# A change to a kernel

A Trainium2 kernel in Tile. Each change is traced through the code before it is run; then its result is given, and at the end why.

## The inputs

The reference program's inputs, by name, type and shape:

~~~text
x: float32 [4, 1024, 256]
ctx_1024: float32 [4, 77, 256]
L0_xattn_Wq: float32 [256, 1024]
L0_xattn_bq: float32 [1024]
L0_xattn_Wk: float32 [256, 1024]
L0_xattn_bk: float32 [1024]
L0_xattn_Wv: float32 [256, 1024]
L0_xattn_bv: float32 [1024]
L0_xattn_Wo: float32 [1024, 256]
L0_xattn_bo: float32 [256]
L0_xattn_gamma: float32 [256]
L0_xattn_beta: float32 [256]
L0_ffn_Wg: float32 [256, 32]
L0_ffn_W1: float32 [32, 256, 128]
L0_ffn_W2: float32 [32, 128, 256]
L0_ffn_W3: float32 [32, 256, 128]
L0_ffn_Ws1: float32 [256, 256]
L0_ffn_Ws2: float32 [256, 256]
L0_ffn_Ws3: float32 [256, 256]
~~~

## The kernel

This version passes the check below. Parts that the changes do not touch are left out, as marked.

~~~python
from contextlib import ExitStack
import concourse.bass as bass
import concourse.tile as tile
from concourse import mybir
from concourse.bass import ds
from concourse.masks import make_identity, make_upper_triangular
from concourse._compat import with_exitstack
F32 = mybir.dt.float32
I32 = mybir.dt.int32
U32 = mybir.dt.uint32
AF = mybir.ActivationFunctionType
ALU = mybir.AluOpType
AX = mybir.AxisListType
P = 128
NE = 32
# ... lines 16 to 22 stand in the diff
    tc: tile.TileContext,
    x: bass.AP,
    cx: bass.AP,
    Wq: bass.AP,
    bq: bass.AP,
    Wk: bass.AP,
    bk: bass.AP,
    Wv: bass.AP,
    bv: bass.AP,
    Wo: bass.AP,
    bo: bass.AP,
    gamma: bass.AP,
    beta: bass.AP,
    Wg: bass.AP,
    W1: bass.AP,
    W2: bass.AP,
    W3: bass.AP,
    Ws1: bass.AP,
    Ws2: bass.AP,
    Ws3: bass.AP,
    out: bass.AP,
):
    nc = tc.nc
    T, D = x.shape
    B, SK, _ = cx.shape
    HD = Wq.shape[1]
    NH, DH = 16, 64
    NM = HD // P
    KC = D // P
    TB = 512
    NB = T // TB
    NC = TB // P
    HS = Ws1.shape[1]
# ... lines 56 to 69 stand in the diff
    make_identity(nc, ident)
    tri = const.tile([P, P], F32, name="tri")
    make_upper_triangular(nc, tri, diag=False)
    ones = const.tile([P, P], F32, name="ones")
    nc.gpsimd.memset(ones, 1.0)
    tri_in = const.tile([NE, NE], F32, name="tri_in")
    make_upper_triangular(nc, tri_in, diag=True)
    neg_half = const.tile([P, NC], F32, name="neg_half")
    nc.gpsimd.memset(neg_half, -0.5)
    iota_e = const.tile([P, NE], F32, name="iota_e")
# ... lines 80 to 102 stand in the diff
    wg = late.tile([P, KC, NE], F32, name="wg")
    ws13 = late.tile([P, KC, 2, HS], F32, name="ws13")
    ws2 = late.tile([P, HS // P, D], F32, name="ws2")
    bq_s = aw.tile([P, NM], F32, name="bq_s")
    wq = aw.tile([P, KC, HD], F32, name="wq")
    wo = aw.tile([P, NM, D], F32, name="wo")
    kt = aw.tile([P, B, NM, 2 * SK], F32, name="kt")
    nc.gpsimd.memset(kt, 0.0)
    v = aw.tile([SK, B, HD], F32, name="v")
    def load(blk):
        xt = late.tile([P, NC, D], F32, tag="xt", name=f"xt_{blk}", bufs=2)
        nc.sync.dma_start(xt, x[blk * TB : (blk + 1) * TB, :].rearrange("(c p) d -> p c d", p=P))
        return xt
    with tc.tile_pool(name="prep", bufs=1) as prep:
        c_sb = prep.tile([SK, B, D], F32, name="c_sb")
        nc.sync.dma_start(c_sb, cx.rearrange("b s d -> s b d"))
        wk = prep.tile([P, KC, HD], F32, name="wk")
        nc.scalar.dma_start(wk, Wk.rearrange("(k p) f -> p k f", p=P))
        bk_s = prep.tile([P, NM], F32, name="bk_s")
        nc.scalar.dma_start(bk_s, bk)
        xt_0 = load(0)
        wv = prep.tile([P, KC, HD], F32, name="wv")
        nc.sync.dma_start(wv, Wv.rearrange("(k p) f -> p k f", p=P))
        bv_s = prep.tile([1, HD], F32, name="bv_s")
        nc.sync.dma_start(bv_s, bv)
        nc.scalar.dma_start(bo_b, bo.partition_broadcast(P))
        nc.scalar.dma_start(bq_s, bq)
        nc.scalar.dma_start(wq, Wq.rearrange("(k p) f -> p k f", p=P))
        nc.scalar.dma_start(wo, Wo.rearrange("(m p) f -> p m f", p=P))
        nc.scalar.dma_start(beta_b, beta.partition_broadcast(P))
        nc.scalar.dma_start(gamma_b, gamma.partition_broadcast(P))
        nc.scalar.dma_start(wg, Wg.rearrange("(k p) e -> p k e", p=P))
# ... lines 135 to 146 stand in the diff
            for b in range(B):
                nc.tensor.transpose(
                    pt[:, b * SK : (b + 1) * SK], c_sb[:, b, k * P : (k + 1) * P], ident[:SK, :SK]
                )
            nc.vector.tensor_copy(cT[:, k, :], pt[:, : B * SK])
        for m in range(NM):
            pk = bank(f"pk_{m}")
            for k in range(KC):
                nc.tensor.matmul(
                    pk[:, : B * SK],
                    wk[:, k, m * P : (m + 1) * P],
                    cT[:, k, :],
                    start=(k == 0),
                    stop=(k == KC - 1),
                )
            for j in range(2):
                r = slice(j * DH, (j + 1) * DH)
                nc.scalar.activation(
                    kt[r, :, m, j * SK : (j + 1) * SK],
                    pk[r, : B * SK].rearrange("p (b s) -> p b s", b=B),
                    AF.Identity,
                    bias=bk_s[r, m : m + 1],
                )
        for b in range(B):
            for h in range(2):
                cols = slice(h * 512, (h + 1) * 512)
                pv = bank(f"pv_{b}_{h}")
                for k in range(KC):
                    nc.tensor.matmul(
                        pv[:SK, :], cT[:, k, b * SK : (b + 1) * SK], wv[:, k, cols], start=(k == 0), stop=False
                    )
                nc.tensor.matmul(pv[:SK, :], ones[0:1, :SK], bv_s[:, cols], start=False, stop=True)
                nc.vector.tensor_copy(v[:, b, cols], pv[:SK, :])
    wkp = att_stack.enter_context(tc.tile_pool(name="wkp", bufs=2))
    def rstd_of(mv, eps, name):
        ve = sm.tile([P, NC], F32, tag="ve", name=f"ve_{name}")
        nc.gpsimd.tensor_scalar_add(ve, mv[:, :, 1], eps)
        rs = sm.tile([P, NC], F32, tag="rs", name=f"rs_{name}")
        nc.gpsimd.tensor_tensor(rs, ve, neg_half, ALU.pow)
        return rs
    def stats(mv, c, src, name):
        st = sm.tile([P, nc.vector.BN_STATS_DIM], F32, tag="st", name=f"st_{name}")
        nc.vector.bn_stats(st, src)
        nc.vector.bn_aggr(mv[:, c, :], st)
    def normal(dst, src, mv, rs, c):
        nc.vector.tensor_scalar(dst, src, mv[:, c, 0:1], rs[:, c : c + 1], ALU.subtract, ALU.mult)
    def means(name):
        return sm.tile([P, NC, 2], F32, tag="mv", name=f"mv_{name}", bufs=6)
    xts, qbs, qTs, QTs, mvs, probs, aTs, xns, xnTs, ohs, tops = ({} for _ in range(11))
    xts[0] = xt_0
    NT = NB * NC
    HB = 2 * P
    def norm_in(blk):
        xt = xts.pop(blk)
        mv = means(f"1_{blk}")
        for c in range(NC):
            stats(mv, c, xt[:, c, :], f"1_{blk}_{c}")
        rs = rstd_of(mv, 1e-5, f"1_{blk}")
        qb = late.tile([P, NC, D], F32, tag="qb", name=f"qb_{blk}", bufs=3)
        for c in range(NC):
            normal(qb[:, c, :], xt[:, c, :], mv, rs, c)
            nc.gpsimd.tensor_tensor(y0[blk][:, c, :], xt[:, c, :], beta_b, ALU.add)
        qbs[blk] = qb
        mvs[blk] = means(f"2_{blk}")
    def turn_in(blk):
        qb = qbs[blk]
        qT = wkp.tile([P, KC, TB], F32, tag="qT", name=f"qT_{blk}")
        for k in range(KC):
            pt = bank(f"pqT_{blk}_{k}")
            for c in range(NC):
                nc.tensor.transpose(pt[:, c * P : (c + 1) * P], qb[:, c, k * P : (k + 1) * P], ident)
            nc.vector.tensor_copy(qT[:, k, :], pt)
        for c in range(NC):
            nc.gpsimd.tensor_tensor(qb[:, c, :], qb[:, c, :], bo_b, ALU.add)
        qTs[blk] = qT
    def project(hb, ms):
        blk, o = hb // 2, hb % 2 * HB
        if ms[0] == 0:
            QTs[hb] = wkp.tile([P, NM, HB], F32, tag="QT", name=f"QT_{hb}")
        QT = QTs[hb]
        for m in ms:
            if m % 2 == 0:
                pq = bank(f"pq_{hb}_{m}")
# ... lines 230 to 235 left out
    def scores(t):
        b = t * P // (T // B)
        QT, o = QTs[t // 2], t % 2 * P
        probs[t] = []
        for g, (m0, m1) in enumerate(GROUPS):
            n = 2 * (m1 - m0)
            sc = bank(f"sc_{t}_{g}")
            for m in range(m0, m1):
                nc.tensor.matmul(
                    sc[:, (m - m0) * 2 * SK : (m - m0 + 1) * 2 * SK],
                    QT[:, m, o : o + P],
                    kt[:, b, m, :],
                    start=True,
                    stop=True,
                )
            sv = sc[:, : n * SK].rearrange("p (h s) -> p h s", s=SK)
            mx = sm.tile([P, 6], F32, tag="mx", name=f"mx_{t}_{g}")
            nc.vector.tensor_reduce(mx[:, :n], sv, AX.X, ALU.max)
            p = wkp.tile([P, 6, SK], F32, tag="p", name=f"p_{t}_{g}", bufs=7)
            nc.vector.tensor_tensor(
                p[:, :n, :], sv, mx[:, :n].unsqueeze(2).to_broadcast([P, n, SK]), ALU.subtract
            )
            nc.scalar.activation(p[:, :n, :], p[:, :n, :], AF.Exp)
            su = sm.tile([P, 6], F32, tag="su", name=f"su_{t}_{g}")
            nc.vector.tensor_reduce(su[:, :n], p[:, :n, :], AX.X, ALU.add)
            nc.vector.reciprocal(su[:, :n], su[:, :n])
            nc.gpsimd.tensor_tensor(
                p[:, :n, :], p[:, :n, :], su[:, :n].unsqueeze(2).to_broadcast([P, n, SK]), ALU.mult
            )
            probs[t].append(p)
    def attend(t):
        b = t * P // (T // B)
        pr = probs.pop(t)
        aT = wkp.tile([P, NM, P], F32, tag="aT", name=f"aT_{t}")
        aTs[t] = aT
        pTs, pas = {}, {}
        for quad in range(5):
            if quad < 4:
                pp = bank(f"pp_{t}_{quad}")
                for i in range(4):
                    h = 4 * quad + i
                    nc.tensor.transpose(pp[:SK, i * P : (i + 1) * P], pr[h // 6][:, h % 6, :], ident)
                pT = wkp.tile([SK, 4, P], F32, tag="pT", name=f"pT_{t}_{quad}", bufs=5)
                if quad % 2:
                    nc.vector.tensor_copy(pT.rearrange("s h q -> s (h q)"), pp[:SK, :])
                else:
                    nc.scalar.copy(pT.rearrange("s h q -> s (h q)"), pp[:SK, :])
                pTs[quad] = pT
            if quad > 0:
                before = quad - 1
                half = before // 2
                if before % 2 == 0:
                    pas[half] = bank(f"pa_{t}_{half}")
                for i in range(4):
                    h = 4 * before + i
                    m = h // 2 - 4 * half
                    r0 = (h % 2) * DH
                    nc.tensor.matmul(
                        pas[half][r0 : r0 + DH, m * P : (m + 1) * P],
                        v[:, b, h * DH : (h + 1) * DH],
                        pTs[before][:, i, :],
                        start=True,
                        stop=True,
                    )
                if before % 2:
                    nc.scalar.copy(aT[:, 4 * half : 4 * half + 4, :].rearrange("p m q -> p (m q)"), pas[half])
    def output(t):
        blk, c = t // NC, t % NC
        aT, qb = aTs.pop(t), qbs[blk]
        po = bank(f"po_{t}")
        for m in range(NM):
            nc.tensor.matmul(po[:, :D], aT[:, m, :], wo[:, m, :], start=(m == 0), stop=(m == NM - 1))
        nc.vector.tensor_tensor(qb[:, c, :], po[:, :D], qb[:, c, :], ALU.add)
        stats(mvs[blk], c, qb[:, c, :], f"2_{t}")
    def settle(blk):
        y, qb, mv = y0[blk], qbs.pop(blk), mvs.pop(blk)
        rs = rstd_of(mv, 1e-3, f"2_{blk}")
        mv3 = means(f"3_{blk}")
        for c in range(NC):
            normal(qb[:, c, :], qb[:, c, :], mv, rs, c)
            nc.gpsimd.tensor_tensor(qb[:, c, :], qb[:, c, :], gamma_b, ALU.mult)
# ... lines 317 to 329 stand in the diff
            for c in range(NC):
                nc.tensor.transpose(pt[:, c * P : (c + 1) * P], xn[:, c, k * P : (k + 1) * P], ident)
            nc.scalar.copy(xnT[:, k, :], pt)
        xnTs[blk] = xnT
    def choose(blk):
        nonlocal msum
        xnT = xnTs[blk]
        lg = bank(f"lg_{blk}")
        for c in range(NC):
            for k in range(KC):
                nc.tensor.matmul(
                    lg[:, c * NE : (c + 1) * NE],
                    xnT[:, k, c * P : (c + 1) * P],
                    wg[:, k, :],
                    start=(k == 0),
                    stop=(k == KC - 1),
                )
        lv = lg[:, : NC * NE].rearrange("p (c e) -> p c e", e=NE)
        mx = sm.tile([P, NC], F32, tag="rmx", name=f"rmx_{blk}", bufs=2)
        nc.vector.tensor_reduce(mx, lv, AX.X, ALU.max)
        pr = sm.tile([P, NC, NE], F32, tag="pr", name=f"pr_{blk}", bufs=2)
        nc.vector.tensor_tensor(pr, lv, mx.unsqueeze(2).to_broadcast([P, NC, NE]), ALU.subtract)
        nc.scalar.activation(pr, pr, AF.Exp)
        su = sm.tile([P, NC], F32, tag="rsu", name=f"rsu_{blk}", bufs=2)
        nc.vector.tensor_reduce(su, pr, AX.X, ALU.add)
        nc.vector.reciprocal(su, su)
        nc.vector.tensor_tensor(pr, pr, su.unsqueeze(2).to_broadcast([P, NC, NE]), ALU.mult)
        top = sm.tile([P, NC, 8], F32, tag="top", name=f"top_{blk}", bufs=2)
        ti = sm.tile([P, NC, 8], U32, tag="ti", name=f"ti_{blk}", bufs=2)
# ... lines 359 to 365 stand in the diff
            oh,
            iota_e.unsqueeze(1).to_broadcast([P, NK, NE]),
            idx.unsqueeze(2).to_broadcast([P, NK, NE]),
            ALU.is_equal,
        )
        mask = sm.tile([P, NC, NE], F32, tag="mask", name=f"mask_{blk}", bufs=2)
        nc.vector.tensor_reduce(mask, oh.rearrange("p (c k) e -> p c e k", k=TOPK), AX.X, ALU.add)
        cum = sm.tile([P, NC + 1, NE], F32, tag="cum", name=f"cum_{blk}", bufs=2)
        if msum is None:
            nc.vector.memset(cum[:, 0, :], 0.0)
        else:
            nc.vector.tensor_copy(cum[:, 0, :], msum)
# ... lines 378 to 388 stand in the diff
            pf[:, : NC * NE], ones, cum[:, :NC, :].rearrange("p c e -> p (c e)"), start=False, stop=True
        )
        oh4 = oh.rearrange("p (c k) e -> p c k e", k=TOPK)
        nc.vector.tensor_tensor(
            oh4,
            oh4,
            pf[:, : NC * NE].rearrange("p (c e) -> p c e", e=NE).unsqueeze(2).to_broadcast([P, NC, TOPK, NE]),
# ... lines 396 to 421 stand in the diff
        hT = late.tile([P, HS // P, TB], F32, tag="hT", name=f"hT_{blk}")
        for f in range(HS // P):
            ph = [bank(f"ph{i}_{blk}_{f}") for i in range(2)]
            for i in range(2):
                for k in range(KC):
                    nc.tensor.matmul(
                        ph[i],
                        ws13[:, k, i, f * P : (f + 1) * P],
                        xnT[:, k, :],
                        start=(k == 0),
                        stop=(k == KC - 1),
                    )
            sg = late.tile([P, TB], F32, tag="sg", name=f"sg_{blk}_{f}", bufs=2)
            nc.scalar.activation(sg, ph[0], AF.Exp, scale=-1.0)
            nc.vector.tensor_scalar_add(sg, sg, 1.0)
            nc.vector.reciprocal(sg, sg)
            nc.vector.tensor_tensor(sg, ph[0], sg, ALU.mult)
            nc.vector.tensor_tensor(hT[:, f, :], ph[1], sg, ALU.mult)
        ohs[blk, "h"] = hT
    def shared_out(blk):
        hT = ohs.pop((blk, "h"))
        for c2 in range(NC // 2):
            pz = bank(f"pz_{blk}_{c2}")
            for c in range(2):
                for f in range(HS // P):
                    nc.tensor.matmul(
                        pz[:, c * D : (c + 1) * D],
                        hT[:, f, (2 * c2 + c) * P : (2 * c2 + c + 1) * P],
                        ws2[:, f, :],
                        start=(f == 0),
                        stop=(f == HS // P - 1),
                    )
            yv = y0[blk][:, 2 * c2 : 2 * c2 + 2, :].rearrange("p c d -> p (c d)")
            nc.vector.tensor_tensor(yv, pz, yv, ALU.add)
    norm_in(0)
    turn_in(0)
    project(0, range(NM))
    xts[1] = load(1)
    for t in range(NT):
        blk, c = t // NC, t % NC
        scores(t)
        if c == 0 and blk + 1 < NB:
            norm_in(blk + 1)
            if blk + 2 < NB:
                xts[blk + 2] = load(blk + 2)
        if t >= 2:
            output(t - 2)
        if t >= 1:
            attend(t - 1)
        if c == 1 and blk + 1 < NB:
            turn_in(blk + 1)
        if t // 2 + 1 < NT // 2:
            project(t // 2 + 1, range(0, NM // 2) if t % 2 == 0 else range(NM // 2, NM))
        if c == 1 and blk >= 1:
            settle(blk - 1)
        if c == 2 and blk >= 1:
            turn_ffn(blk - 1)
        if c == 3 and blk >= 1:
            choose(blk - 1)
            shared(blk - 1)
        if c == 0 and blk >= 2:
            place(blk - 2)
            shared_out(blk - 2)
    output(NT - 2)
    attend(NT - 1)
    output(NT - 1)
    att_stack.close()
    bw = ctx.enter_context(tc.tile_pool(name="bw", bufs=1, reuse_waits="tile"))
    w13 = bw.tile([P, NE, KC, 2, H], F32, name="w13")
    w2 = bw.tile([P, NE, D], F32, name="w2")
    EG = 8
    for e in range(0, NE, EG):
        nc.sync.dma_start(w13[:, e : e + EG, :, 0, :], W1[e : e + EG].rearrange("e (k p) h -> p e k h", p=P))
        nc.sync.dma_start(w13[:, e : e + EG, :, 1, :], W3[e : e + EG].rearrange("e (k p) h -> p e k h", p=P))
        nc.sync.dma_start(w2[:, e : e + EG, :], W2[e : e + EG].rearrange("e h d -> h e d"))
    settle(NB - 1)
    place(NB - 2)
    shared_out(NB - 2)
    turn_ffn(NB - 1)
    choose(NB - 1)
    shared(NB - 1)
    place(NB - 1)
    shared_out(NB - 1)
    msum_end = const.tile([P, NE], F32, name="msum_end")
# ... lines 506 to 517 stand in the diff
    nc.vector.tensor_copy(nt, n_sh)
    p_end = bank("p_end")
    nc.tensor.matmul(p_end[:NE, 0:1], tri_in, nt, start=True, stop=True)
    end = tb.tile([NE, 1], F32, name="end")
# ... lines 522 to 591 stand in the diff
    def expert_mid(j, gT):
        ph = bank(f"peh_{j}")
        for k in range(KC):
            nc.tensor.matmul(
                ph[:, : 2 * H],
                gT[:, k, :],
                w13f[:, ds(ev[j] * (KC * 2 * H) + k * 2 * H, 2 * H)],
                start=(k == 0),
                stop=(k == KC - 1),
            )
        h = bp.tile([P, H], F32, tag="h", name=f"h_{j}")
        nc.scalar.activation(h, ph[:, :H], AF.Silu)
        nc.vector.tensor_tensor(h, ph[:, H : 2 * H], h, ALU.mult)
        return h
    def expert_turn(j, h):
        pt = bank(f"phT_{j}")
        nc.tensor.transpose(pt[:, :P], h, ident)
        hT = bp.tile([P, P], F32, tag="ehT", name=f"ehT_{j}")
        nc.scalar.copy(hT, pt[:, :P])
        return hT
# ... lines 612 to 667 stand in the diff
    import concourse.bacc as _bacc
    import concourse.tile as _tile
    from concourse import mybir as _mybir
    from concourse.bass_utils import run_bass_kernel_spmd as _run
    given = {k: _np.asarray(a) for k, a in inputs.items()}
    att, ffn = "L0_xattn_", "L0_ffn_"
    def columns(a):
        return a.reshape(-1, P).T
    laid = {
        "x": given["x"].reshape(-1, given["x"].shape[-1]),
        "ctx": given["ctx_1024"],
        "Wq": given[att + "Wq"],
        "bq": columns(given[att + "bq"]),
        "Wk": given[att + "Wk"],
        "bk": columns(given[att + "bk"]),
        "Wv": given[att + "Wv"],
        "bv": given[att + "bv"].reshape(1, -1),
        "Wo": given[att + "Wo"],
        "bo": given[att + "bo"],
        "gamma": given[att + "gamma"],
        "beta": given[att + "beta"],
        "Wg": given[ffn + "Wg"],
        "W1": given[ffn + "W1"],
        "W2": given[ffn + "W2"],
        "W3": given[ffn + "W3"],
        "Ws1": given[ffn + "Ws1"],
        "Ws2": given[ffn + "Ws2"],
        "Ws3": given[ffn + "Ws3"],
    }
    nc = _bacc.Bacc("TRN2", target_bir_lowering=False, num_devices=1)
    arrays, args = {}, []
    for name, a in laid.items():
        a = _np.ascontiguousarray(a)
        arrays[f"in_{name}"] = a
        args.append(nc.dram_tensor(f"in_{name}", a.shape, _mybir.dt.from_np(a.dtype), kind="ExternalInput").ap())
    shape, dtype = _OUT
    o = nc.dram_tensor(
        "out_0", (shape[0] * shape[1], shape[2]), _mybir.dt.from_np(_np.dtype(dtype)), kind="ExternalOutput"
    )
    args.append(o.ap())
    with _tile.TileContext(nc) as tc:
        kernel_body(tc, *args)
    r = _run(nc, [arrays], core_ids=[0])
    return r.results[0]["out_0"].reshape(shape)
~~~

## The check

Each version is built for the chip and then run in the instruction-level simulator with its race detector on. The run must end, and the outputs must be finite and agree with the reference within bounds. A version can fail by a data race, a semaphore race, a deadlock, NaN or inf, wrong values, a read of memory that it has not written, or a refusal by the build. The simulator fills memory that was never written with NaN and refuses most reads of bytes that still belong to an earlier tile. Tile gives a tile its slot at its first write; tiles of one tag take their slots in the order in which the code first writes them, while other ready work may be reordered; a deadlock over slots is found when the kernel is built. The race detector takes semaphore waits and drains, with what follows from them, as order. Queue order serves between TensorE's matmuls and transposes, except in the row-tile case below; on another engine it does not order a compute instruction's write after an earlier compute instruction's read, whatever the distance. It also counts as data races, when nothing orders them, two engines on one PSUM bank and 32-partition quadrant, reads included; two matmuls from different row tiles of one tiling mode into one bank and quadrant; and two Pool instructions in which different Q7 cores both read or both write the same 16 partitions, the cores being counted from each operand's start partition. A wait on an engine's compute instruction covers its earlier compute instructions. Most reads of SBUF or PSUM bytes last written under another tensor's name are refused, padding included.

## Change 1, to the kernel above

~~~diff
--- before.py
+++ after.py
@@ -16,7 +16,8 @@
 SYNC = mybir.DependencyInfo(mybir.DependencyClass.Sync, mybir.DependencyReason.DATA)
 TOPK = 4
 LINES = 33
-WIDE = 8
+PLACES = LINES * P
+AUX = 16
 @with_exitstack
 def kernel_body(
     ctx: ExitStack,
@@ -56,14 +57,15 @@
     H = W1.shape[2]
     CAP = 4 * T * TOPK // NE
     NJ = T * TOPK // P + NE
+    ROW = D + AUX
+    IDX, CODE, WGT, OFF = D, D + TOPK, D + 2 * TOPK, D + 3 * TOPK
     NK = NC * TOPK
     GROUPS = ((0, 3), (3, 6), (6, 8))
     const = ctx.enter_context(tc.tile_pool(name="const", bufs=1))
     dram = ctx.enter_context(tc.tile_pool(name="dram", bufs=1, space=bass.MemoryType.DRAM))
     ps = ctx.enter_context(tc.tile_pool(name="ps", bufs=8, space=bass.MemoryType.PSUM))
-    toks = dram.tile([NE * LINES, P * WIDE], I32, tag="toks", name="toks")
-    xs = dram.tile([T, D], F32, tag="xs", name="xs")
-    ys = dram.tile([NJ * P, D], F32, tag="ys", name="ys")
+    xr = dram.tile([NE * PLACES + P, ROW], F32, tag="xr", name="xr")
+    ys = dram.tile([T * TOPK + P, D], F32, tag="ys", name="ys")
     def bank(name):
         return ps.tile([P, 512], F32, tag="bank", name=name)
     ident = const.tile([P, P], F32, name="ident")
@@ -80,23 +82,46 @@
     nc.gpsimd.iota(iota_e, [[1, NE]], base=0, channel_multiplier=0, allow_small_or_imprecise_dtypes=True)
     iota_j = const.tile([P, NJ], F32, name="iota_j")
     nc.gpsimd.iota(iota_j, [[1, NJ]], base=0, channel_multiplier=0, allow_small_or_imprecise_dtypes=True)
+    iota_c = const.tile([P, T * TOPK // P], F32, name="iota_c")
+    nc.gpsimd.iota(
+        iota_c,
+        [[TOPK * P, T // P], [1, TOPK]],
+        base=0,
+        channel_multiplier=TOPK,
+        allow_small_or_imprecise_dtypes=True,
+    )
     iota_p = const.tile([P, 1], F32, name="iota_p")
     nc.gpsimd.iota(iota_p, [[0, 1]], base=0, channel_multiplier=1, allow_small_or_imprecise_dtypes=True)
-    lines_e = const.tile([NE, 1], F32, name="lines_e")
-    nc.gpsimd.iota(lines_e, [[0, 1]], base=0, channel_multiplier=LINES, allow_small_or_imprecise_dtypes=True)
-    pos_all = const.tile([P, NB, NC * TOPK], F32, name="pos_all")
-    idx_all = const.tile([P, NB, NC * TOPK], F32, name="idx_all")
-    w_all = const.tile([P, NB, NC * TOPK], F32, name="w_all")
+    first_e = const.tile([NE, 1], F32, name="first_e")
+    nc.gpsimd.iota(
+        first_e,
+        [[0, 1]],
+        base=-NE * PLACES,
+        channel_multiplier=PLACES,
+        allow_small_or_imprecise_dtypes=True,
+    )
+    first_r = const.tile([1, NE], F32, name="first_r")
+    nc.gpsimd.iota(
+        first_r, [[PLACES, NE]], base=0, channel_multiplier=0, allow_small_or_imprecise_dtypes=True
+    )
+    none = const.tile([P, ROW], F32, name="none")
+    nc.gpsimd.memset(none, 0.0)
+    nc.gpsimd.memset(none[:, IDX : IDX + TOPK], -1.0)
+    nc.gpsimd.iota(
+        none[:, OFF : OFF + 1],
+        [[0, 1]],
+        base=T * TOPK,
+        channel_multiplier=1,
+        allow_small_or_imprecise_dtypes=True,
+    )
+    nones = [nc.sync.dma_start(xr[NE * PLACES :, :], none).ins]
     y0 = [const.tile([P, NC, D], F32, name=f"y0_{b}") for b in range(NB)]
-    toks_flat = toks.rearrange("l (t w) -> (l t) w", w=WIDE)
     scatters = []
     msum = None
     late_stack, att_stack = ExitStack(), ExitStack()
     late = late_stack.enter_context(tc.tile_pool(name="late", bufs=1, side="right"))
     sm = late_stack.enter_context(tc.tile_pool(name="sm", bufs=4, side="right"))
     aw = att_stack.enter_context(tc.tile_pool(name="aw", bufs=1))
-    tok_id = late.tile([P, T // P, WIDE], I32, name="tok_id")
-    nc.gpsimd.iota(tok_id, [[P, T // P], [0, WIDE]], base=0, channel_multiplier=1)
     gamma_b = late.tile([P, D], F32, name="gamma_b")
     beta_b = late.tile([P, D], F32, name="beta_b")
     bo_b = late.tile([P, D], F32, name="bo_b")
@@ -135,12 +160,6 @@
         nc.scalar.dma_start(ws13[:, :, 0, :], Ws1.rearrange("(k p) f -> p k f", p=P))
         nc.scalar.dma_start(ws13[:, :, 1, :], Ws3.rearrange("(k p) f -> p k f", p=P))
         nc.scalar.dma_start(ws2, Ws2.rearrange("(k p) f -> p k f", p=P))
-        zeros = prep.tile([P, NE * LINES], I32, name="zeros")
-        nc.gpsimd.memset(zeros, 0)
-        cleared = nc.sync.dma_start(
-            toks.rearrange("l t -> (l t)").rearrange("(p w f) -> p w f", p=P, w=WIDE),
-            zeros.unsqueeze(1).to_broadcast([P, WIDE, NE * LINES]),
-        )
         cT = prep.tile([P, KC, B * SK], F32, name="cT")
         for k in range(KC):
             pt = bank(f"pcT_{k}")
@@ -317,13 +336,12 @@
             nc.gpsimd.tensor_tensor(y[:, c, :], y[:, c, :], qb[:, c, :], ALU.add)
             stats(mv3, c, y[:, c, :], f"3_{blk}_{c}")
         rs3 = rstd_of(mv3, 1e-5, f"3_{blk}")
-        xn = late.tile([P, NC, D], F32, tag="xn", name=f"xn_{blk}", bufs=2)
+        xn = late.tile([P, NC, ROW], F32, tag="xn", name=f"xn_{blk}", bufs=3)
         for c in range(NC):
-            normal(xn[:, c, :], y[:, c, :], mv3, rs3, c)
-        nc.sync.dma_start(xs[blk * TB : (blk + 1) * TB, :].rearrange("(c p) d -> p c d", p=P), xn)
+            normal(xn[:, c, :D], y[:, c, :], mv3, rs3, c)
         xns[blk] = xn
     def turn_ffn(blk):
-        xn = xns.pop(blk)
+        xn = xns[blk]
         xnT = late.tile([P, KC, TB], F32, tag="xnT", name=f"xnT_{blk}")
         for k in range(KC):
             pt = bank(f"pxn_{blk}_{k}")
@@ -359,7 +377,7 @@
         for c in range(NC):
             nc.vector.max(top[:, c, :], pr[:, c, :])
             nc.vector.max_index(ti[:, c, :], top[:, c, :], pr[:, c, :])
-        idx = idx_all[:, blk, :]
+        idx = sm.tile([P, NK], F32, tag="idx", name=f"idx_{blk}", bufs=3)
         nc.vector.tensor_copy(idx.rearrange("p (c k) -> p c k", k=TOPK), ti[:, :, :TOPK])
         oh = late.tile([P, NK, NE], F32, tag="oh", name=f"oh_{blk}")
         nc.vector.tensor_tensor(
@@ -378,11 +396,11 @@
         for c in range(NC):
             nc.vector.tensor_tensor(cum[:, c + 1, :], cum[:, c, :], mask[:, c, :], ALU.add)
         msum = cum[:, NC, :]
-        ohs[blk], tops[blk] = (oh, mask, cum), top
+        ohs[blk], tops[blk] = (oh, mask, cum, idx), top
     def place(blk):
-        oh, mask, cum = ohs.pop(blk)
-        top = tops.pop(blk)
-        idx, pos = idx_all[:, blk, :], pos_all[:, blk, :]
+        oh, mask, cum, idx = ohs.pop(blk)
+        top, xn = tops.pop(blk), xns.pop(blk)
+        pos = sm.tile([P, NK], F32, tag="pos", name=f"pos_{blk}", bufs=2)
         pf = bank(f"pf_{blk}")
         nc.tensor.matmul(pf[:, : NC * NE], tri, mask.rearrange("p c e -> p (c e)"), start=True, stop=False)
         nc.tensor.matmul(
@@ -396,26 +414,24 @@
             ALU.mult,
         )
         nc.vector.tensor_reduce(pos, oh, AX.X, ALU.add)
-        row = sm.tile([P, NK], I32, tag="row", name=f"row_{blk}", bufs=2)
-        nc.vector.scalar_tensor_tensor(row, idx, float(LINES * P), pos, ALU.mult, ALU.add)
+        row = sm.tile([P, NK], I32, tag="row", name=f"row_{blk}", bufs=3)
+        nc.vector.scalar_tensor_tensor(row, idx, float(PLACES), pos, ALU.mult, ALU.add)
+        fours = [a.rearrange("p (c k) -> p c k", k=TOPK) for a in (idx, iota_c[:, blk * NK : (blk + 1) * NK], pos)]
+        nc.gpsimd.tensor_copy(xn[:, :, IDX : IDX + TOPK], fours[0])
+        nc.gpsimd.tensor_copy(xn[:, :, CODE : CODE + TOPK], fours[1])
+        nc.gpsimd.memset(xn[:, :, OFF:], 0.0)
         nc.vector.scalar_tensor_tensor(
-            w_all[:, blk, :].rearrange("p (c k) -> p c k", k=TOPK),
-            pos.rearrange("p (c k) -> p c k", k=TOPK),
-            float(CAP),
-            top[:, :, :TOPK],
-            ALU.is_lt,
-            ALU.mult,
+            xn[:, :, WGT : WGT + TOPK], fours[2], float(CAP), top[:, :, :TOPK], ALU.is_lt, ALU.mult
         )
         for i in range(NK):
             sct = nc.gpsimd.indirect_dma_start(
-                out=toks_flat,
+                out=xr,
                 out_offset=bass.IndirectOffsetOnAxis(ap=row[:, i : i + 1], axis=0),
-                in_=tok_id[:, blk * NC + i // TOPK, :],
+                in_=xn[:, i // TOPK, :],
                 in_offset=None,
             )
-            tc.declare_no_dep(sct.ins, group="scatter", reason="distinct entries")
-            tc.add_to_no_dep_group("scatter", sct.ins)
-            tc.add_manual_dep(sct.ins, cleared.ins.name, SYNC, reason="the list is cleared first")
+            tc.declare_no_dep(sct.ins, group="rows", reason="distinct rows")
+            tc.add_to_no_dep_group("rows", sct.ins)
             scatters.append(sct.ins)
     def shared(blk):
         xnT = xnTs.pop(blk)
@@ -506,12 +522,30 @@
     nc.vector.tensor_copy(msum_end, msum)
     late_stack.close()
     tb = ctx.enter_context(tc.tile_pool(name="tb", bufs=1))
+    RG = 8
+    def registers(table, j0, engine, most):
+        _, vals = nc.values_load_multi_w_load_instructions(
+            table[0:1, j0 : j0 + RG],
+            engines=[engine],
+            min_val=0,
+            max_val=most,
+            skip_runtime_bounds_check_because="whole numbers by their making",
+        )
+        return vals
+    p_row = bank("p_row")
+    nc.tensor.matmul(p_row[0:1, :NE], ones[:, 0:1], msum_end, start=True, stop=True)
+    ends = tb.tile([1, NE], I32, name="ends")
+    nc.vector.tensor_tensor(ends, p_row[0:1, :NE], first_r, ALU.add)
+    for e0 in range(0, NE, RG):
+        for r in registers(ends, e0, mybir.EngineType.SP, NE * PLACES - P):
+            pad = nc.sync.dma_start(xr[ds(r, P), :], none)
+            tc.declare_no_dep(pad.ins, group="rows", reason="distinct rows")
+            tc.add_to_no_dep_group("rows", pad.ins)
+            nones.append(pad.ins)
     p_cnt = bank("p_cnt")
     nc.tensor.matmul(p_cnt[:NE, 0:1], msum_end, ones[:, 0:1], start=True, stop=True)
-    cnt = tb.tile([NE, 1], F32, name="cnt")
-    nc.vector.tensor_copy(cnt, p_cnt[:NE, 0:1])
     n_up = tb.tile([NE, 1], I32, name="n_up")
-    nc.vector.tensor_scalar_add(n_up, cnt, float(P - 1))
+    nc.vector.tensor_scalar_add(n_up, p_cnt[:NE, 0:1], float(P - 1))
     n_sh = tb.tile([NE, 1], I32, name="n_sh")
     nc.vector.tensor_single_scalar(n_sh, n_up, 7, op=ALU.logical_shift_right)
     nt = tb.tile([NE, 1], F32, name="nt")
@@ -522,70 +556,68 @@
     nc.vector.tensor_copy(end, p_end[:NE, 0:1])
     start = tb.tile([NE, 1], F32, name="start")
     nc.vector.tensor_tensor(start, end, nt, ALU.subtract)
-    p_tot = bank("p_tot")
-    nc.tensor.matmul(p_tot[:, 0:1], ones[:NE, :], nt, start=True, stop=True)
-    last = tb.tile([P, 1], F32, name="last")
-    nc.vector.tensor_scalar_add(last, p_tot[:, 0:1], -1.0)
-    jt = tb.tile([P, NJ], F32, name="jt")
-    nc.vector.tensor_scalar(jt, iota_j, last, None, ALU.min)
     oj = tb.tile([NE, NJ], F32, name="oj")
     oj2 = tb.tile([NE, NJ], F32, name="oj2")
-    nc.vector.tensor_scalar(oj, jt[:NE, :], start, None, ALU.is_ge)
-    nc.vector.tensor_scalar(oj2, jt[:NE, :], end, None, ALU.is_ge)
+    nc.vector.tensor_scalar(oj, iota_j[:NE, :], start, None, ALU.is_ge)
+    nc.vector.tensor_scalar(oj2, iota_j[:NE, :], end, None, ALU.is_ge)
     nc.vector.tensor_tensor(oj, oj, oj2, ALU.subtract)
-    line = tb.tile([NE, 1], F32, name="line")
-    nc.vector.tensor_tensor(line, lines_e, start, ALU.subtract)
-    nt_b = tb.tile([NE, P], F32, name="nt_b")
-    nc.vector.tensor_scalar(nt_b, ones[:NE, :], nt, float(P), ALU.mult, ALU.mult)
+    off = tb.tile([NE, 1], F32, name="off")
+    nc.vector.scalar_tensor_tensor(off, start, -float(P), first_e, ALU.mult, ALU.add)
+    p_r = bank("p_r")
+    nc.tensor.matmul(p_r[0:1, :NJ], off, oj, start=True, stop=True)
+    p_any = bank("p_any")
+    nc.tensor.matmul(p_any[0:1, :NJ], ones[:NE, 0:1], oj, start=True, stop=True)
+    r_off = tb.tile([1, NJ], F32, name="r_off")
+    nc.vector.scalar_tensor_tensor(r_off, iota_j[0:1, :], float(P), p_any[0:1, :NJ], ALU.mult, ALU.mult)
+    nc.vector.tensor_scalar_add(r_off, r_off, float(NE * PLACES))
+    r_tab = tb.tile([1, NJ], I32, name="r_tab")
+    nc.vector.tensor_tensor(r_tab, r_off, p_r[0:1, :NJ], ALU.add)
+    e_col = tb.tile([NE, P], F32, name="e_col")
+    nc.vector.tensor_scalar(e_col, ones[:NE, :], iota_p[:NE, :], None, ALU.mult)
     p_e = bank("p_e")
-    nc.tensor.matmul(p_e[0:1, :NJ], iota_p[:NE, :], oj, start=True, stop=True)
+    nc.tensor.matmul(p_e[:, :NJ], e_col, oj, start=True, stop=True)
+    e_all = tb.tile([P, NJ], F32, name="e_all")
+    nc.vector.tensor_copy(e_all, p_e[:, :NJ])
     e_tab = tb.tile([1, NJ], I32, name="e_tab")
-    nc.vector.tensor_copy(e_tab, p_e[0:1, :NJ])
-    p_base = bank("p_base")
-    nc.tensor.matmul(p_base[:, :NE], nt_b, tri[:NE, :NE], start=True, stop=True)
-    base = tb.tile([P, NE], F32, name="base")
-    nc.vector.tensor_copy(base, p_base[:, :NE])
-    g_tab = tb.tile([P, NJ], I32, name="g_tab")
-    for j0 in range(0, NJ, P):
-        n = min(P, NJ - j0)
-        p_l = bank(f"p_l_{j0}")
-        nc.tensor.matmul(p_l[:n, 0:1], oj[:, j0 : j0 + n], line, start=True, stop=True)
-        jc = tb.tile([P, 1], F32, name=f"jc_{j0}")
-        nc.vector.tensor_scalar(jc, iota_p, float(j0), last, ALU.add, ALU.min)
-        li = tb.tile([P, 1], I32, name=f"li_{j0}")
-        nc.vector.tensor_tensor(li[:n, :], p_l[:n, 0:1], jc[:n, :], ALU.add)
-        lt = tb.tile([P, P, WIDE], I32, name=f"lt_{j0}")
-        got = nc.gpsimd.indirect_dma_start(
-            out=lt[:n].rearrange("l t w -> l (t w)"),
-            out_offset=None,
-            in_=toks,
-            in_offset=bass.IndirectOffsetOnAxis(ap=li[:n, 0:1], axis=0),
-        )
-        for s in scatters:
-            tc.add_manual_dep(got.ins, s.name, SYNC, reason="reads what was scattered")
-        lf = tb.tile([P, P], F32, name=f"lf_{j0}")
-        nc.vector.tensor_copy(lf[:n, :], lt[:n, :, 0])
-        p_t = bank(f"p_t_{j0}")
-        nc.tensor.transpose(p_t[:, :n], lf[:n, :], ident[:n, :n])
-        nc.vector.tensor_copy(g_tab[:, j0 : j0 + n], p_t[:, :n])
-    bp = ctx.enter_context(tc.tile_pool(name="bp", bufs=3))
+    nc.vector.tensor_copy(e_tab, e_all[0:1, :])
+    bp_stack = ExitStack()
+    bp = bp_stack.enter_context(tc.tile_pool(name="bp", bufs=3))
     w13f = w13.rearrange("p e k i h -> p (e k i h)")
     w2f = w2.rearrange("p e d -> p (e d)")
-    RG = 8
-    ev = []
+    ev, groups, sents = [], {}, []
     def fetch(j):
-        g = bp.tile([P, D], F32, tag="g", name=f"g_{j}", bufs=6)
-        nc.gpsimd.indirect_dma_start(
-            out=g,
-            out_offset=None,
-            in_=xs,
-            in_offset=bass.IndirectOffsetOnAxis(ap=g_tab[:, j : j + 1], axis=0),
+        if j % RG:
+            return
+        g = bp.tile([P, RG, ROW], F32, tag="g", name=f"g_{j}")
+        for i, r in enumerate(registers(r_tab, j, mybir.EngineType.SP, NE * PLACES)):
+            got = nc.sync.dma_start(g[:, i, :], xr[ds(r, P), :])
+            for x in scatters + nones:
+                tc.add_manual_dep(got.ins, x.name, SYNC, reason="reads what was scattered")
+        ev.extend(registers(e_tab, j, mybir.EngineType.PE, NE - 1))
+        eq = bp.tile([P, RG, TOPK], F32, tag="eq", name=f"eq_{j}")
+        nc.vector.tensor_tensor(
+            eq,
+            g[:, :, IDX : IDX + TOPK],
+            e_all[:, j : j + RG].unsqueeze(2).to_broadcast([P, RG, TOPK]),
+            ALU.is_equal,
         )
-        return g
-    def expert_in(j, g):
+        cw = bp.tile([P, RG, 2, TOPK], F32, tag="cw", name=f"cw_{j}")
+        nc.vector.tensor_tensor(
+            cw,
+            g[:, :, CODE : CODE + 2 * TOPK].rearrange("p g (i k) -> p g i k", k=TOPK),
+            eq.unsqueeze(2).to_broadcast([P, RG, 2, TOPK]),
+            ALU.mult,
+        )
+        own = bp.tile([P, RG, 2], F32, tag="own", name=f"own_{j}")
+        nc.vector.tensor_reduce(own, cw, AX.X, ALU.add)
+        place_ = bp.tile([P, RG], I32, tag="place", name=f"place_{j}")
+        nc.vector.tensor_tensor(place_, own[:, :, 0], g[:, :, OFF], ALU.add)
+        groups[j // RG] = g, own, place_
+    def expert_in(j, _):
+        g = groups[j // RG][0]
         pt = bank(f"pgT_{j}")
         for k in range(KC):
-            nc.tensor.transpose(pt[:, k * P : (k + 1) * P], g[:, k * P : (k + 1) * P], ident)
+            nc.tensor.transpose(pt[:, k * P : (k + 1) * P], g[:, j % RG, k * P : (k + 1) * P], ident)
         gT = bp.tile([P, KC, P], F32, tag="gT", name=f"gT_{j}")
         nc.vector.tensor_copy(gT.rearrange("p k t -> p (k t)"), pt[:, :D])
         return gT
@@ -612,56 +644,46 @@
     def expert_out(j, hT):
         py = bank(f"py_{j}")
         nc.tensor.matmul(py[:, :D], hT, w2f[:, ds(ev[j] * D, D)], start=True, stop=True)
-        y = bp.tile([P, D], F32, tag="y", name=f"y_{j}", bufs=4)
-        nc.vector.tensor_copy(y, py[:, :D])
-        nc.sync.dma_start(ys[j * P : (j + 1) * P, :], y)
+        y = bp.tile([P, D], F32, tag="y", name=f"y_{j}", bufs=6)
+        _, own, place_ = groups[j // RG]
+        i = j % RG
+        nc.vector.tensor_scalar(y, py[:, :D], own[:, i, 1:2], None, ALU.mult)
+        sent = nc.gpsimd.indirect_dma_start(
+            out=ys,
+            out_offset=bass.IndirectOffsetOnAxis(ap=place_[:, i : i + 1], axis=0),
+            in_=y,
+            in_offset=None,
+        )
+        tc.declare_no_dep(sent.ins, group="results", reason="distinct places")
+        tc.add_to_no_dep_group("results", sent.ins)
+        sents.append(sent.ins)
     steps = [expert_in, expert_mid, expert_turn, expert_out]
-    FIRST = 3
+    FIRST = RG
     made = {}
     for j in range(NJ + FIRST + len(steps)):
         if j < NJ:
-            if j % RG == 0:
-                _, vals = nc.values_load_multi_w_load_instructions(
-                    e_tab[0:1, j : j + RG],
-                    engines=[mybir.EngineType.PE],
-                    min_val=0,
-                    max_val=NE - 1,
-                    skip_runtime_bounds_check_because="a sum of a one-hot column times 0..31",
-                )
-                ev.extend(vals)
             made[j, 0] = fetch(j)
         for i, step in enumerate(steps):
             jj = j - FIRST - i
             if 0 <= jj < NJ:
                 made[jj, i + 1] = step(jj, made.pop((jj, i)))
-    for blk in range(NB):
-        oh = bp.tile([P, NK, NE], F32, tag="oh", name=f"ohc_{blk}", bufs=2)
-        nc.vector.tensor_tensor(
-            oh,
-            iota_e.unsqueeze(1).to_broadcast([P, NK, NE]),
-            idx_all[:, blk, :].unsqueeze(2).to_broadcast([P, NK, NE]),
-            ALU.is_equal,
-        )
-        nc.vector.tensor_tensor(oh, oh, base.unsqueeze(1).to_broadcast([P, NK, NE]), ALU.mult)
-        yb = bp.tile([P, NK], F32, tag="yb", name=f"yb_{blk}", bufs=2)
-        nc.vector.tensor_reduce(yb, oh, AX.X, ALU.add)
-        yrow = bp.tile([P, NK], I32, tag="yrow", name=f"yrow_{blk}", bufs=NB)
-        nc.vector.tensor_tensor(yrow, yb, pos_all[:, blk, :], ALU.add)
-        y = y0[blk]
-        for c in range(NC):
-            for k in range(TOPK):
-                i = c * TOPK + k
-                g = bp.tile([P, D], F32, tag="gy", name=f"gy_{blk}_{i}", bufs=8)
-                nc.gpsimd.indirect_dma_start(
-                    out=g,
-                    out_offset=None,
-                    in_=ys,
-                    in_offset=bass.IndirectOffsetOnAxis(ap=yrow[:, i : i + 1], axis=0),
-                )
-                nc.vector.scalar_tensor_tensor(
-                    y[:, c, :], g, w_all[:, blk, i : i + 1], y[:, c, :], ALU.mult, ALU.add
-                )
-        nc.sync.dma_start(out[blk * TB : (blk + 1) * TB, :].rearrange("(c p) d -> p c d", p=P), y)
+    bp_stack.close()
+    tl = ctx.enter_context(tc.tile_pool(name="tl", bufs=4))
+    HC = NC // 2
+    ysk = ys[: T * TOPK, :].rearrange("(b c p k) d -> b p c k d", c=HC, p=P, k=TOPK)
+    for hb in range(2 * NB):
+        blk, c0 = hb // 2, hb % 2 * HC
+        g = tl.tile([P, HC, TOPK, D], F32, tag="gy", name=f"gy_{hb}")
+        got = nc.sync.dma_start(g, ysk[hb])
+        for x in sents:
+            tc.add_manual_dep(got.ins, x.name, SYNC, reason="reads what was scattered")
+        y = y0[blk][:, c0 : c0 + HC, :]
+        nc.gpsimd.tensor_tensor(g[:, :, 0, :], g[:, :, 0, :], g[:, :, 1, :], ALU.add)
+        nc.vector.tensor_tensor(g[:, :, 2, :], g[:, :, 2, :], g[:, :, 3, :], ALU.add)
+        nc.vector.tensor_tensor(y, y, g[:, :, 2, :], ALU.add)
+        nc.vector.tensor_tensor(y, y, g[:, :, 0, :], ALU.add)
+        r0 = hb * HC * P
+        nc.scalar.dma_start(out[r0 : r0 + HC * P, :].rearrange("(c p) d -> p c d", p=P), y)
 _OUT = ((4, 1024, 256), "float32")
 def kernel(**inputs):
     import numpy as _np
~~~

### Trace

1. Hunks in order.
- Constants: `PLACES = 33*128 = 4224`, `AUX = 16`, `ROW = 272`; `IDX, CODE, WGT, OFF = 256, 260, 264, 268`.
- DRAM: `toks` and `xs` go; new `xr` [135296, 272]; `ys` becomes [16512, 256].
- `const`: `iota_c`, `first_e`, `first_r`, `none` [128, 272]; a DMA of `none` into the last 128 rows of `xr`. `tok_id` and the clearing DMA go.
- `settle`, `turn_ffn`: tag `xn` is [128, 4, 272], `bufs=3`, kept until `place`.
- `choose`, `place`: `idx`, `pos`, `row` in `sm`; aux columns written into `xn`; rows scattered into `xr`, group "rows".
- Tail: `ends`, 32 pad DMAs at register offsets; `r_tab`, `e_all`, `e_tab`.
- `fetch` loads 8 tiles per group into tag `g` (3 slots), forms `eq`, `cw`, `own`, `place_`.
- `expert_out` scales and scatters into `ys`; `FIRST = 8`; new pool `tl` sums four results per token.

2. Sizes. T = 4096, D = 256, KC = 2, NB = 8, NC = 4, NK = 16, NJ = 128 + 32 = 160, CAP = 2048. A count is at most 4096, so a pad spans rows up to 4096 + 128 = 4224 = PLACES, inside the expert's region. The largest row index, 135295, is exact in fp32.

3. Is `none` ordered among its writers? `memset(none, 0.0)`, the memset of -1 over `IDX`, and the `iota` into `OFF` all start at partition 0, so each Q7 core keeps its own 16 partitions, and Tile tracks the overlap on the tile. The three Pool writes into `xn` in `place` also start at partition 0, with sources starting there too.

4. Are all 272 columns of `xn` written before the scatter? `normal` writes 0:256, the copies 256:260 and 260:264, the vector op 264:268, `memset(xn[:, :, OFF:], 0.0)` 268:272. The row is complete.

5. Slots. `xn_b` is written in `settle(b)` at block b+1, c = 1, and last read by the scatters of `place(b)` at block b+2, c = 0, before `settle(b+1)` at c = 1. In the tail `settle(7)` precedes `place(6)`: two live, three slots. `idx` spans `choose(b)` to `place(b)`: in the code's order one is live of three.

6. Code values. `iota_c[p, tile*4 + k] = tile*512 + 4p + k = 4*token + k`. The slice `blk*16 : (blk+1)*16` viewed as (c k) gives tile = 4*blk + c, matching token `blk*512 + c*128 + p`. The read view `(b c p k)` with c = 2 gives row ((2*hb + c)*128 + p)*4 + k, the same number; hb = 5 maps to blk 2, c0 = 2, tiles 10 and 11, `r0 = 1280`. They agree.

7. Do pads and scatters overlap? Expert e's scatters fill e*4224 + 0..cnt-1; `ends = cnt + first_r` starts the pad at e*4224 + cnt. Disjoint, as `declare_no_dep` claims. The bound is 135168 - 128 = 135040; e = 31 gives at most 130944 + 4096 = 135040. The first `none` DMA covers 135168 onward, apart from both.

8. `r_tab`. For an active j of expert e: `off = -128*start + e*4224 - 135168`, `r_off = 128*j + 135168`, sum e*4224 + 128*(j - start). For j at or past the total, `oj` is zero, so r = 135168, the `none` rows. An expert with nt = 0 has start = end and a zero row. The last tile ends at 128*nt <= cnt + 127, inside the pad, so every fetched row has been written. Each `got` carries `add_manual_dep` on `scatters + nones`, and the pads join `nones` before `fetch` runs.

9. Selection. A real row holds four distinct experts, so `eq` has one 1 for `e_all[:, j]`; `own[:, :, 0]` is the code, `own[:, :, 1]` the weight, `OFF` is 0. A pad row has index -1: `eq` is 0, weight 0, `place_ = 16384 + p`, inside `ys`. Its x is zero, so y is zero and finite. In one scatter the indices are unique, since pad rows within a 128-row window come from distinct partitions of `none`.

10. Are places distinct across scatters? Real places are: each of the 16384 codes occurs once. Pad places are not. A tile with cnt mod 128 = r > 0 holds pad rows 0..127-r, so nearly every expert's last tile writes `ys[16384]` and the rows after it. The total of nt is about 128 + 16, so roughly 16 idle tiles, j near 144..159, each write all of 16384..16511.

11. What orders those writes? `declare_no_dep(sent.ins, group="results", reason="distinct places")` removes the write-after-write edge among all `sent`. The remaining chain is slot reuse of tag `y`, `bufs=6`: the `tensor_scalar` into `y_{j+6}` waits for scatter j, so j precedes j+6. Scatters j and j+1..j+5 have no such link. The Trainium skill, "DMA: Bandwidth & Descriptors", states that DMAs through one engine or queue are not ordered and that only the completion semaphore orders them. For j = 158 and 159, both idle unless the total reaches 159, the same 128 rows of `ys` are written with no data wait between them. Tile could add a wait when it reuses a DMA semaphore, but no printed line serialises neighbours. The data is zero both times and never read, so values are unharmed; the accesses are still two unordered writes.

12. Group slots. `g_j` for j = 0, 8, 16 take three slots; `g_24` is fetched at trip 24 and needs group 0 free. Group 0's last `expert_in` (jj = 7) is at trip 15, its last `expert_out`, reading `own` and `place_`, at trip 7 + 8 + 3 = 18. No cycle. `ev` for jj = 0..7 is filled at trip 0, first used at trip 9; at trip 16, by the code's order, 19 PE values are live (jj = 5..23), against 14 at trip 8 before, and the register limit is not stated in the Trainium skill.

13. Space. In the tail, per partition: `y0` 32 KiB, `w13` 32*2*2*128*4 = 64 KiB, `w2` 32 KiB, tag `g` 3*8704 B, `y` 6 KiB, `tl` 4*8 KiB: about 192 KiB, and about 208 KiB with the small tiles, if `bp` and `tl` are counted together, but `bp_stack.close()` separates them. While `late` is open, `xn` grows from 8192 B to 13056 B as `tok_id` (1 KiB) leaves; the pool totals are not summed here.

14. Operand legality. `ends`, `r_off`, `r_tab`, `n_up` and the scale of `py` each take one PSUM input. GpSimd touches only SBUF. All new SP DMAs are fp32 to fp32. `tl` reads of `ys[:16384]` wait on all `sents`; Pool writes `g[:, :, 0]`, vector writes `g[:, :, 2]`, and the final read of slice 0 follows through Tile.

15. Weighing. Values trace correctly and no unwritten read appears. The register count and attention-phase space are open build risks, only possible. The overlap of step 11 is present on the data's likely counts: neighbouring idle tiles write rows 16384..16511 of `ys` under a false no-dependency claim. The forecast is a DRAM data race there, with a pass possible if Tile's semaphores happen to order the scatters.

Verdict before the run: it fails with a data race (chance of passing: 30 in 100).

### Result

The version failed with a data race.

~~~text
RaceCondition: Single-core race (core 0)
WRITE(ys_64) without proper synchronization with prior op WRITE(ys_64) that updates DMASW4_49 to 304, but this WRITE only waited on DMASW4_49 >= 288. Both are SDMA packets (numbered per (queue, engine) ring, over the whole run, in the order their producers registered them): prior is packet #148 on SWDGE queue 0 (qPoolDynamic) engine 7; current is packet #152 on SWDGE queue 0 (qPoolDynamic) engine 5: different SDMA engines of one queue, and nothing but a waited semaphore orders packets across engines. Remedy: wait the earlier DMA's semaphore before issuing the later one, or keep every packet of [cut]
Prior Instruction I-6653 :  PL DMACopy wait:S[DVE_49]>=1179 out=[dt.float32@ys_64_set:[[256, 16512], [1, 256]]] in=[dt.float32@y_20_6649_set:[[256, 128], [1, 256]], dt.int32@place_16_6249_set+4:[[8, 128], [1, 1]], R[Pool_last_index_6651]] queue=qPoolDynamic mode=Copy oob_is_err=True cce_op=AluOpType.bypass single_packet=False ant_dge_precooked=False  update:S[DMASW4_49]+=16
Current Instruction I-6792 :  PL DMACopy wait:S[DVE_49]>=1192 out=[dt.float32@ys_64_set:[[256, 16512], [1, 256]]] in=[dt.float32@y_24_6788_set:[[256, 128], [1, 256]], dt.int32@place_24_6476_set:[[8, 128], [1, 1]], R[Pool_last_index_6790]] queue=qPoolDynamic mode=Copy oob_is_err=True cce_op=AluOpType.bypass single_packet=False ant_dge_precooked=False  update:S[DMASW0_49]+=16
~~~

## Trying a fix

Steps 10 and 11 found it: `y_20` and `y_24` feed the prior and current scatters into `ys_64`, four apart under `bufs=6`; the current one waited only for `DMASW4_49` 288, not 304. The shared pad places need one distinct 128-row range per tile. The message is cut.

~~~diff
--- before.py
+++ after.py
@@ -66,5 +66,5 @@
     ps = ctx.enter_context(tc.tile_pool(name="ps", bufs=8, space=bass.MemoryType.PSUM))
     xr = dram.tile([NE * PLACES + P, ROW], F32, tag="xr", name="xr")
-    ys = dram.tile([T * TOPK + P, D], F32, tag="ys", name="ys")
+    ys = dram.tile([T * TOPK + NJ * P, D], F32, tag="ys", name="ys")
     def bank(name):
         return ps.tile([P, 512], F32, tag="bank", name=name)
@@ -115,4 +115,5 @@
         allow_small_or_imprecise_dtypes=True,
     )
+    nc.gpsimd.memset(none[:, OFF + 1 : OFF + 2], float(P))
     nones = [nc.sync.dma_start(xr[NE * PLACES :, :], none).ins]
     y0 = [const.tile([P, NC, D], F32, name=f"y0_{b}") for b in range(NB)]
@@ -612,5 +613,8 @@
         nc.vector.tensor_reduce(own, cw, AX.X, ALU.add)
         place_ = bp.tile([P, RG], I32, tag="place", name=f"place_{j}")
-        nc.vector.tensor_tensor(place_, own[:, :, 0], g[:, :, OFF], ALU.add)
+        spare = bp.tile([P, RG], F32, tag="spare", name=f"spare_{j}")
+        nc.vector.tensor_tensor(spare, iota_j[:, j : j + RG], g[:, :, OFF + 1], ALU.mult)
+        nc.vector.tensor_tensor(spare, spare, g[:, :, OFF], ALU.add)
+        nc.vector.tensor_tensor(place_, own[:, :, 0], spare, ALU.add)
         groups[j // RG] = g, own, place_
     def expert_in(j, _):
~~~

A pad row q in tile j now goes to 16384 + 128*j + q, at most 36863 of 36864 rows, exact in fp32. Real rows hold 0 in column `OFF + 1`, so their codes stay. All places are then distinct, which makes the no-dependency claim true. The new tile takes little space. The remaining risk is a later fault, in the last scatters or the summing loop over `tl`, that this race hid; a pass is likelier. Chance of passing: 79 in 100.

The patched version passed the check.

The pass bears out the cause: with a separate range of pad places per tile, the declaration "distinct places" is true for every scatter into `ys`. The patch cures the fault and adds no order between the scatters. One range per tile is sufficient but not needed: the slots of `y` already order scatter j before scatter j + 6, so six ranges used in turn would also keep the unordered scatters apart (not run). It gives up 20352 more rows of `ys` in DRAM, a small tile and two vector instructions per group. The patched version was not run on a chip.

## Why change 1 failed

The message states the deciding rule: only a waited semaphore orders packets across SDMA engines. `declare_no_dep` removes Tile's own wait, so the distinctness of the rows has to hold for every row written, pad rows included.

Before the change each tile wrote its own rows, `ys[j * P : (j + 1) * P, :]`, by a plain DMA, so no two writes shared a row.

On a chip (not run) the writes would overlap unordered too, but the code settles that both write zeros to rows that `ys[: T * TOPK, :]` never reads, so only the checker objects.

The trace in hindsight. The forecast was right, and steps 10 and 11 decided it. Step 11 chose idle tiles 158 and 159 as its example; the race came earlier, between expert-final tiles j = 20 and 24, the case step 10 named.

The build succeeded, which settles the register doubt of step 12 and the space doubt of step 13. Tile's semaphores did not happen to order the pair, the one way to a pass that step 15 left open. The patched version's pass shows no later fault behind this race.

To carry over. When indirect scatters are put in a no-dependency group as writing distinct rows, list the destination indices of pad and idle rows as well as real ones, across all scatters that can be in flight together. A shared dump region makes the claim false even if its contents are never read.
